# A change to a kernel

A Trainium2 kernel in Tile for eight cores. Each change is traced through the code before it is run; then its result is given, and at the end why.

## The inputs

From the reference program:

~~~python
kernel_name = 'mk_flamingo_gated_d1_seqx_r4_ba3ac8'
~~~

The reference program's inputs, by name, type and shape, before any split over the cores:

~~~text
x: bfloat16 [32, 128, 512]
ctx_2048: bfloat16 [32, 128, 512]
g_xattn: bfloat16 [1]
g_ffn: bfloat16 [1]
L0_xattn_Wq: bfloat16 [128, 128]
L0_xattn_bq: bfloat16 [128]
L0_xattn_Wk: bfloat16 [128, 128]
L0_xattn_bk: bfloat16 [128]
L0_xattn_Wv: bfloat16 [128, 128]
L0_xattn_bv: bfloat16 [128]
L0_ffn_rms_weight: bfloat16 [512]
L0_ffn_router_w: bfloat16 [512, 8]
L0_ffn_w_gate: bfloat16 [8, 512, 256]
L0_ffn_w_up: bfloat16 [8, 512, 256]
L0_ffn_w_down: bfloat16 [8, 256, 512]
L0_ffn_sw_gate: bfloat16 [512, 256]
L0_ffn_sw_up: bfloat16 [512, 256]
L0_ffn_sw_down: bfloat16 [256, 512]
~~~

## The kernel

This version passes the check below.

~~~python
import numpy as np
import ml_dtypes
import concourse.tile as tile
from concourse import mybir
A = mybir.AluOpType
AF = mybir.ActivationFunctionType
BF = mybir.dt.bfloat16
F32 = mybir.dt.float32
I32 = mybir.dt.int32
U32 = mybir.dt.uint32
ET = mybir.EngineType
AX = mybir.AxisListType
NB = 4
NE = 8
T = 64
BOUND = 64.0 * 4.0
def input_shard_spec():
    eight = ("core_a", "core_b", "hbm")
    return {"x": (eight, None, None), "ctx_2048": (eight, None, None)}
class Op:
    __slots__ = ("eng", "dur", "deps", "fn", "prio", "acq", "rel", "end", "start", "n", "lag", "use")
class Sched:
    HOP, SELF = 0.2, 0.1
    def __init__(self, res):
        self.t = dict(PE=8.8, ACT=8.8, DVE=8.8, POOL=8.8)
        self.free = {k: [0.0] * n for k, n in res.items()}
        self.held = {}
        self.ops, self.last = [], {}
    def op(self, eng, dur, deps, fn, prio, acq=None, rel=None, lag=0.0, use=None):
        o = Op()
        o.use = use
        o.eng, o.dur, o.fn, o.prio, o.acq, o.rel, o.lag = eng, dur, fn, prio, acq, rel, lag
        o.deps = [d for d in deps if d is not None]
        o.end = o.start = None
        o.n = len(self.ops)
        self.ops.append(o)
        return o
    def load(self, t):
        o = Op()
        o.eng, o.end = "DMA", t
        return o
    def est(self, o):
        t = 0.0
        for d in o.deps:
            if d.end is None:
                return None
            t = max(t, d.end + (self.SELF if d.eng == o.eng else self.HOP))
        if o.acq is not None and o.acq not in self.held:
            f = [x for x in self.free[o.acq[0]] if x is not None]
            if not f:
                return None
            t = max(t, min(f) + self.HOP)
        return t + o.lag
    def run(self):
        todo = list(self.ops)
        while todo:
            best = {}
            for o in todo:
                e = self.est(o)
                if e is not None:
                    engs = self.t if o.eng == "ALL" else (o.eng,)
                    at = max(e, max(self.t[k] for k in engs)) if o.eng != "ALL" else e
                    best.setdefault(o.eng, []).append((at, o))
            pick = None
            for eng, c in best.items():
                t0 = min(at for at, _ in c)
                now = max(t0, self.t[eng]) if eng != "ALL" else t0
                at, o = min(((at, o) for at, o in c if at <= now + 1e-6),
                            key=lambda z: ((z[1].prio(now) if callable(z[1].prio) else z[1].prio), z[1].n))
                if pick is None or at < pick[0]:
                    pick = (at, o)
            assert pick is not None, [(o.eng, o.n) for o in todo]
            at, o = pick
            todo.remove(o)
            r = None
            if o.acq is not None:
                if o.acq not in self.held:
                    fr = self.free[o.acq[0]]
                    i = min((x, i) for i, x in enumerate(fr) if x is not None)[1]
                    fr[i] = None
                    self.held[o.acq] = i
                r = self.held[o.acq]
            elif o.rel is not None or o.use is not None:
                r = self.held[o.rel if o.rel is not None else o.use]
            dur = o.dur * (1.5 if o.eng == "PE" and at < 30 else 1.0)
            o.start, o.end = at, at + dur
            o.fn(r)
            if o.rel is not None:
                self.free[o.rel[0]][self.held.pop(o.rel)] = o.end
            if o.eng == "ALL":
                for k in self.t:
                    self.t[k] = max(self.t[k], at) + 0.3
            else:
                self.t[o.eng] = o.end
                self.last[o.eng] = o
def _consts():
    p = np.arange(128)
    ident = np.eye(128, dtype=np.float32)
    ipad = np.zeros((128, 2, 4, 32), np.float32)
    for g in range(2):
        for j in range(4):
            for d in range(16):
                ipad[64 * g + 16 * j + d, g, j, d] = 1.0
    ones = np.ones((128, 128), np.float32)
    blk = (p[:, None] // 32 == np.arange(4)[None, :]).astype(np.float32)
    aug = (p % 32 == 16).astype(np.float32)[:, None]
    iota = np.tile(np.arange(8, dtype=np.float32)[None, :], (128, 1))
    return np.concatenate([ident, ipad.reshape(128, 256), ones, blk, aug, iota], axis=1)
def kernel(tc, ins, outs):
    nc = tc.nc
    out = outs[0]
    x, ctx = ins["x"], ins["ctx_2048"]
    ctab = _consts()
    NCONST = ctab.shape[1]
    table = nc.inline_tensor(ctab.astype(ml_dtypes.bfloat16))
    from contextlib import ExitStack
    with ExitStack() as es:
        cp = es.enter_context(tc.sbuf_pool(name="const", bufs=1))
        wk = es.enter_context(tc.sbuf_pool(name="work", bufs=2))
        pp = es.enter_context(tc.psum_pool(name="psum", bufs=1))
        Sb = [pp.tile([128, 2, 512], F32, name=f"S{i}") for i in range(2)]
        Ob = pp.tile([128, 4, 4, 17], F32, name="O")
        Gb = [pp.tile([128, 512], F32, name=f"G{i}") for i in range(2)]
        Db = pp.tile([128, 512], F32, name="D")
        def ctile(shape, dt, name):
            return cp.tile(shape, dt, name=name)
        cst = ctile([128, NCONST], BF, "cst")
        xs = [ctile([128, 512], BF, f"xs{b}") for b in range(NB)]
        cs = [ctile([128, 512], BF, f"cs{b}") for b in range(NB)]
        wqkv = [ctile([128, 128], BF, f"w{n}") for n in "qkv"]
        bqk = ctile([128, 2], BF, "bqk")
        bv = ctile([128, 1], BF, "bv")
        gts = ctile([128, 2], BF, "gts")
        rmsw = ctile([128, 4], BF, "rmsw")
        rw = ctile([128, 4, NE], BF, "rw")
        dma = nc.sync.dma_start
        with nc.allow_non_contiguous_dma("small vectors"):
            dma(out=xs[0][:], in_=x[0])
            dma(out=cst[:], in_=table[:, :])
            dma(out=wqkv[1][:], in_=ins["L0_xattn_Wk"][:, :])
            dma(out=cs[0][:], in_=ctx[0])
            dma(out=wqkv[0][:], in_=ins["L0_xattn_Wq"][:, :])
            for i, n in enumerate("qk"):
                dma(out=bqk[:, i:i + 1], in_=ins[f"L0_xattn_b{n}"][:].unsqueeze(1))
            dma(out=wqkv[2][:], in_=ins["L0_xattn_Wv"][:, :])
            dma(out=xs[1][:], in_=x[1])
            dma(out=cs[1][:], in_=ctx[1])
            dma(out=gts[:, 0:1], in_=ins["g_xattn"][:].partition_broadcast(128))
            dma(out=gts[:, 1:2], in_=ins["g_ffn"][:].partition_broadcast(128))
            dma(out=bv[:], in_=ins["L0_xattn_bv"][:].unsqueeze(1))
            dma(out=rmsw[:], in_=ins["L0_ffn_rms_weight"][:].rearrange("(k p) -> p k", p=128))
            dma(out=rw[:], in_=ins["L0_ffn_router_w"][:, :].rearrange("(k p) e -> p k e", p=128))
        for b in range(2, NB):
            dma(out=xs[b][:], in_=x[b])
            dma(out=cs[b][:], in_=ctx[b])
        wg, wu, wd = [None] * 9, [None] * 9, [None] * 9
        order = [8] + list(range(8))
        for e in order:
            wg[e] = ctile([128, 4, 256], BF, f"wg{e}")
            wu[e] = ctile([128, 4, 256], BF, f"wu{e}")
            wd[e] = ctile([128, 2, 512], BF, f"wd{e}")
            sg = ins["L0_ffn_sw_gate"][:, :] if e == 8 else ins["L0_ffn_w_gate"][e]
            su = ins["L0_ffn_sw_up"][:, :] if e == 8 else ins["L0_ffn_w_up"][e]
            sd = ins["L0_ffn_sw_down"][:, :] if e == 8 else ins["L0_ffn_w_down"][e]
            dma(out=wg[e][:], in_=sg.rearrange("(k p) f -> p k f", p=128))
            dma(out=wu[e][:], in_=su.rearrange("(k p) f -> p k f", p=128))
            dma(out=wd[e][:], in_=sd.rearrange("(k p) f -> p k f", p=128))
        ident = cst[:, 0:128]
        ipad = cst[:, 128:384].rearrange("p (g c) -> p g c", g=2)
        ones = cst[:, 384:512]
        blk = cst[:, 512:516]
        augc = cst[:, 516:517]
        iota8 = cst[:, 517:525]
        mhalf = ctile([128, 1], F32, "mhalf")
        warm = ctile([128, 1], F32, "warm")
        nc.vector.memset(mhalf[:], -0.5)
        nc.scalar.activation(warm[:], mhalf[:], AF.Exp)
        xn = [ctile([128, 512], BF, f"xn{b}") for b in range(NB)]
        qT = [ctile([128, 2, 512], BF, f"qT{b}") for b in range(NB)]
        kT = [ctile([128, 2, 512], BF, f"kT{b}") for b in range(NB)]
        va = [ctile([128, 4, 8, 17], BF, f"va{b}") for b in range(NB)]
        x1 = [ctile([128, 512], F32, f"x1_{b}") for b in range(NB)]
        On = [ctile([128, 4, 128], BF, f"On{b}") for b in range(NB)]
        hn = [ctile([128, 512], BF, f"hn{b}") for b in range(NB)]
        hT = [ctile([128, 4, 128], BF, f"hT{b}") for b in range(NB)]
        wde = [ctile([128, NE], BF, f"wde{b}") for b in range(NB)]
        aT = [ctile([128, 9, 2, 128], BF, f"aT{b}") for b in range(NB)]
        qkmax = ctile([128, 2, NB, 2], F32, "qkmax")
        wqT = ctile([128, 2, 128], BF, "wqT")
        wkT = ctile([128, 2, 128], BF, "wkT")
        wvT = ctile([128, 128], BF, "wvT")
        qkb = ctile([128, 4], F32, "qkb")
        gt = ctile([128, 2], F32, "gt")
        gbv = ctile([128, 1], F32, "gbv")
        augf = ctile([128, 1], F32, "augf")
        blkf = ctile([128, 4], F32, "blkf")
        sch = Sched(dict(S=2, G=2, D=1, O=1, P=8, a0=8))
        op = sch.op
        L = {}
        for i, n in enumerate(["x0", "cst", "wk", "c0", "wq", "bqk", "bqk", "wv", "x1", "c1", "gts", "gts", "bv", "rmsw", "rw", "x2", "c2", "x3", "c3"]):
            L[n] = sch.load(10.9 + 0.4 * i)
        for i, e in enumerate(order):
            for j, n in enumerate(("wg", "wu", "wd")):
                L[n, e] = sch.load(18.5 + 0.72 * (3 * i + j))
        nop = lambda r: None
        mm = nc.tensor.matmul
        V = nc.vector
        small = lambda shape, tag, dt=F32, bufs=2: wk.tile(shape, dt, tag=tag, name=tag, bufs=bufs)
        S0 = 0.5
        def w_mm(wt, i, ncol):
            rhs = cst[:, 128:384] if ncol == 256 else ident
            o1 = op("PE", 0.13, [L["cst"], L["w" + "qkv"[i]]], lambda r: mm(Gb[r][:, 0:ncol], lhsT=wqkv[i][:], rhs=rhs, start=True, stop=True), S0, acq=("G", "w", i))
            dst = wt[:].rearrange("p a b -> p (a b)") if ncol == 256 else wt[:]
            return op("ACT", 0.27, [o1], lambda r: nc.scalar.copy(dst, Gb[r][:, 0:ncol]), S0, rel=("G", "w", i))
        wk_ok = w_mm(wkT, 1, 256)
        wq_ok = w_mm(wqT, 0, 256)
        def qkb_mm(r):
            for i in range(2):
                for g in range(2):
                    mm(Db[:, 2 * i + g:2 * i + g + 1], lhsT=ipad[:, g, :], rhs=bqk[:, i:i + 1], start=True, stop=True)
        def qkb_fin(r):
            V.tensor_copy(augf[:], augc)
            V.tensor_copy(blkf[:], blk)
            V.tensor_copy(qkb[:], Db[:, 0:4])
            V.tensor_scalar(qkb[:, 2:4], qkb[:, 2:4], augf[:, 0:1], None, op0=A.add)
        o = op("PE", 0.1, [L["cst"], L["bqk"]], qkb_mm, S0, acq=("D", "b"))
        qkb_ok = op("DVE", 0.5, [o], qkb_fin, S0, rel=("D", "b"))
        wv_ok = w_mm(wvT, 2, 128)
        o = op("ACT", 0.1, [L["gts"]], lambda r: nc.scalar.activation(gt[:], gts[:], AF.Tanh), 1.5)
        gt_ok = op("DVE", 0.1, [o, L["bv"]], lambda r: V.tensor_scalar(gbv[:], bv[:], gt[:, 0:1], None, op0=A.mult), 1.5)
        def blank(b, prio):
            def f(r):
                nc.gpsimd.memset(va[b][:, :, :, 16:17], 1.0)
                nc.gpsimd.memset(On[b][:], 0.0)
            def f2(r):
                for t in (hn, hT, wde):
                    nc.gpsimd.memset(t[b][:], 0.0)
            o = op("POOL", 0.6, [L["x%d" % b]], f, prio)
            return op("POOL", 0.9, [o], f2, prio + 3)
        def prep(b, prio, act):
            z = {}
            def f1(r):
                z["st"], z["mv"], z["ve"], z["rs"] = small([128, 6], "st1"), small([128, 2], "mv1"), small([128, 1], "ve1"), small([128, 1], "rs1")
                V.bn_stats(z["st"][:], xs[b][:])
            o = op("DVE", 0.6, [L["x%d" % b]], f1, prio)
            o = op("DVE", 0.08, [o], lambda r: V.bn_aggr(z["mv"][:], z["st"][:]), prio)
            o = op("DVE", 0.07, [o], lambda r: V.tensor_scalar(z["ve"][:], z["mv"][:, 1:2], 1e-5, None, op0=A.add), prio)
            o = op("POOL", 0.5, [o], lambda r: nc.gpsimd.tensor_tensor(z["rs"][:], z["ve"][:], mhalf[:], A.pow), 0)
            xn_ok = op("DVE", 0.33, [o], lambda r: V.tensor_scalar(xn[b][:], xs[b][:], z["mv"][:, 0:1], z["rs"][:, 0:1], op0=A.subtract, op1=A.mult), prio)
            z["blank"] = blank(b, prio)
            ok = {}
            def proj(which, g, on_act):
                wt, src, dst, c0 = (wqT, xn[b], qT[b], 0) if which == "q" else (wkT, cs[b], kT[b], 2)
                dep = [wq_ok, xn_ok] if which == "q" else [wk_ok, L["c%d" % b]]
                key = ("G", "p", b, which, g)
                o = op("PE", 0.27, dep, lambda r: mm(Gb[r][:], lhsT=wt[:, g, :], rhs=src[:], start=True, stop=True), prio, acq=key)
                bias = qkb[:, c0 + g:c0 + g + 1]
                if on_act:
                    ok[which, g] = op("ACT", 0.57, [o, qkb_ok], lambda r: nc.scalar.activation(dst[:, g, :], Gb[r][:], AF.Identity, bias=bias), prio, rel=key)
                else:
                    ok[which, g] = op("DVE", 0.66, [o, qkb_ok], lambda r: V.tensor_scalar(dst[:, g, :], Gb[r][:], bias, None, op0=A.add), prio, rel=key)
            proj("k", 0, act)
            proj("q", 0, act)
            proj("k", 1, False)
            proj("q", 1, False)
            key = ("G", "p", b, "v")
            def fv_(r):
                for kc in range(4):
                    mm(Gb[r][:, kc * 128:kc * 128 + 128], lhsT=cs[b][:, kc * 128:kc * 128 + 128], rhs=wvT[:], start=True, stop=True)
            o = op("PE", 0.27, [wv_ok, L["c%d" % b]], fv_, prio, acq=key)
            ok["v"] = op("DVE", 0.6, [o, z["blank"]], lambda r: V.tensor_copy(va[b][:, :, :, 0:16], Gb[r][:].rearrange("p (k h d) -> p k h d", k=4, h=8)), prio, rel=key)
            def am(i, t):
                return lambda r: V.tensor_reduce(out=qkmax[:, i, b, :], in_=t[:], axis=AX.X, op=A.max, apply_absolute_value=True)
            ok["mx"] = [op("DVE", 1.14, [ok["k", 0], ok["k", 1]], am(1, kT[b]), prio),
                        op("DVE", 1.14, [ok["q", 0], ok["q", 1]], am(0, qT[b]), prio)]
            return ok
        flags = {}
        def bound(b, deps, prio):
            prod, bm = ctile([128, 2], F32, f"prod{b}"), ctile([1, 1], F32, f"bm{b}")
            flag = ctile([1, 1], I32, f"flag{b}")
            flags[b] = flag
            key = ("G", "bd", b)
            def f2(r):
                for j in range(4):
                    mm(Gb[r][0:1, j * 2:j * 2 + 2], lhsT=blkf[:, j:j + 1], rhs=prod[:], start=True, stop=True)
            o = op("DVE", 0.08, deps, lambda r: V.tensor_tensor(prod[:], qkmax[:, 0, b, :], qkmax[:, 1, b, :], A.mult), prio)
            o = op("PE", 0.15, [o, qkb_ok], f2, prio, acq=key)
            o = op("DVE", 0.08, [o], lambda r: V.tensor_reduce(out=bm[:], in_=Gb[r][0:1, 0:8], axis=AX.X, op=A.max), prio, rel=key)
            return op("DVE", 0.08, [o], lambda r: V.tensor_scalar(flag[:], bm[:], BOUND, None, op0=A.is_gt), prio)
        def true_max(b):
            mx = small([128, 2, 4, 4], "mx")
            for g in range(2):
                for qc in range(4):
                    for j in range(4):
                        ps = Sb[j % 2][:, (j // 2) % 2, :]
                        mm(ps, lhsT=qT[b][32 * j:32 * j + 32, g, qc * 128:qc * 128 + 128], rhs=kT[b][32 * j:32 * j + 32, g, :], start=True, stop=True)
                        V.reduce_max(mx[:, g, qc, j:j + 1], ps, axis=AX.X)
            for g in range(2):
                ps = Sb[0][:, g, :]
                for qc in range(4):
                    nm = small([128, 4, 32], "nm", BF)
                    V.memset(nm[:], 0.0)
                    V.tensor_scalar(nm[:, :, 16:17], mx[:, g, qc, :].unsqueeze(2), -1.0, None, op0=A.mult)
                    mm(ps[:, qc * 128:qc * 128 + 128], lhsT=nm[:].rearrange("p a b -> p (a b)"), rhs=ident, start=True, stop=True)
                V.tensor_tensor(qT[b][:, g, :], qT[b][:, g, :], ps, A.add)
        Pt = {}
        scored = {}
        def score_mm(h, s):
            u, r, hh = h // 8, h // 2 % 4, h % 2
            b, g = divmod(u, 2)
            for i in range(2):
                j = 2 * hh + i
                mm(Sb[s][:, i, :], lhsT=kT[b][32 * j:32 * j + 32, g, r * 128:r * 128 + 128], rhs=qT[b][32 * j:32 * j + 32, g, :], start=True, stop=True)
        def exp_(h, s):
            nc.scalar.activation(Pt[h][:], Sb[s][:], AF.Exp, scale=0.25)
        def guard(bs):
            def f(r):
                fvs = [nc.values_load(flags[b][0:1, 0:1], min_val=0, max_val=1) for b in bs]
                for b, fv in zip(bs, fvs):
                    with tc.If(fv > 0):
                        true_max(b)
                        if b == 0:
                            for h in sorted(scored, key=lambda h: h not in Pt):
                                score_mm(h, scored[h])
                                if h in Pt:
                                    exp_(h, scored[h])
            return f
        preps = {0: prep(0, 0.9, True)}
        flag_ok = {0: bound(0, preps[0]["mx"], 0.2)}
        guards = {0: op("ALL", 0.0, [flag_ok[0]], guard([0]), 0, lag=0.4)}
        for b in range(1, NB):
            preps[b] = prep(b, 3.0 if b == 1 else 5.0 + b, False)
            flag_ok[b] = bound(b, preps[b]["mx"], 3.0)
        exps, avs, on_ok = {}, {}, {}
        def ffn_waits(now):
            return any(o.end is None and o.prio >= 4 and o.eng == "PE" and (lambda e: e is not None and e <= now)(sch.est(o)) for o in bulk)
        bulk = []
        def score_prio(now):
            s = sch.free["S"]
            ok = [x for x in s if x is not None]
            pair = len(ok) == 2 and max(ok) + sch.HOP <= now
            lastS = getattr(sch.last.get("PE"), "prio", None) is score_prio
            if pair or lastS or sch.t["ACT"] < now + 0.25 or not ffn_waits(now):
                return 0.5
            return 9.0
        for h in range(64):
            u, r, hh = h // 8, h // 2 % 4, h % 2
            b, g = divmod(u, 2)
            if h == 16:
                guards[1] = op("ALL", 0.0, [flag_ok[1], exps[13]], guard([1]), 0, lag=0.1)
            if h == 32:
                guards[2] = guards[3] = op("ALL", 0.0, [flag_ok[2], flag_ok[3], exps[29]], guard([2, 3]), 0, lag=0.1)
            def f_s(r_, h=h):
                if guards[0].end is None:
                    scored[h] = r_
                score_mm(h, r_)
            def f_e(r_, h=h):
                Pt[h] = small([128, 2, 512], "P", BF, bufs=8)
                exp_(h, r_)
            def f_a(r_, h=h, u=u, r=r, hh=hh, b=b, g=g):
                P = Pt.pop(h)
                for i in range(2):
                    j = 2 * hh + i
                    for qc in range(4):
                        first = h % 8 == 0 and i == 0 and qc == 0
                        last = h % 8 == 7 and i == 1 and qc == 3
                        mm(Ob[:, qc, j, :], lhsT=P[:, i, qc * 128:qc * 128 + 128], rhs=va[b][:, r, 4 * g + j, :], start=first, stop=last, skip_group_check=True)
            pk = preps[b]
            o = op("PE", 0.30, [pk["k", g], pk["q", g], exps.get(h - 2)] + ([guards[b]] if b else []), f_s, score_prio, acq=("S", h))
            o2 = op("POOL", 0.0, [], nop, 0) if False else None
            exps[h] = op("ACT", 0.91, [o], f_e, 1.0, rel=("S", h))
            prev = avs.get(h - 1)
            avs[h] = op("PE", 0.21, [exps[h], pk["v"], guards[0], prev if h % 8 else None, avs.get(h - 8)], f_a, 1.0, acq=("O", u))
            if h % 8 == 7:
                rc = {}
                def f_r(r_, rc=rc):
                    rc["t"] = small([128, 4, 4], "rc")
                    V.reciprocal(rc["t"][:], Ob[:, :, :, 16])
                def f_n(r_, rc=rc, b=b, g=g):
                    V.tensor_tensor(On[b][:, :, 64 * g:64 * g + 64].rearrange("p q (h d) -> p q h d", h=4), Ob[:, :, :, 0:16],
                                    rc["t"][:].unsqueeze(3).to_broadcast([128, 4, 4, 16]), A.mult)
                o = op("DVE", 0.17, [avs[h]], f_r, 0.5)
                on_ok[u] = op("DVE", 0.34, [o], f_n, 0.5, rel=("O", u))
        a_ok, x1_ok = {}, {}
        def unit(u):
            b, g = divmod(u, 2)
            rs_ = slice(64 * g, 64 * g + 64)
            tk = rs_
            c = 0.6 + 0.01 * u
            z = {}
            key = ("G", "t1", u)
            def f_t1(r):
                for qc in range(4):
                    mm(Gb[r][:, qc * 128:qc * 128 + 128], lhsT=On[b][:, qc, :], rhs=ident, start=True, stop=True)
            def f_x1(r):
                V.scalar_tensor_tensor(x1[b][rs_, :], Gb[r][rs_, :], gt[rs_, 0:1], xs[b][rs_, :], op0=A.mult, op1=A.add)
            def f_bn(r):
                z["st"], z["mv"], z["ve"], z["rs"] = small([128, 6], "st2"), small([128, 2], "mv2"), small([128, 1], "ve2"), small([128, 1], "rs2")
                V.bn_stats(z["st"][rs_, :], x1[b][rs_, :])
            o = op("PE", 0.27, [on_ok[u], gt_ok], f_t1, c, acq=key)
            x_ok = op("DVE", 0.66, [o], f_x1, c, rel=key)
            o = op("DVE", 0.6, [x_ok], f_bn, c)
            o = op("DVE", 0.08, [o], lambda r: V.bn_aggr(z["mv"][rs_, :], z["st"][rs_, :]), c)
            o = op("DVE", 0.07, [o], lambda r: V.tensor_scalar(z["ve"][rs_, :], z["mv"][rs_, 1:2], 1.0 + 1e-6, 1e-11, op0=A.mult, op1=A.add), c)
            o = op("POOL", 0.5, [o], lambda r: nc.gpsimd.tensor_tensor(z["rs"][rs_, :], z["ve"][rs_, :], mhalf[rs_, :], A.pow), 0)
            h_ok = op("DVE", 0.45, [o, preps[b]["v"]], lambda r: V.tensor_scalar(hn[b][rs_, :], x1[b][rs_, :], z["mv"][rs_, 0:1], z["rs"][rs_, 0:1], op0=A.subtract, op1=A.mult), c)
            if g == 1:
                x1_ok[b] = op("DVE", 0.33, [h_ok], lambda r: V.tensor_scalar(x1[b][:], x1[b][:], gbv[:, 0:1], None, op0=A.add), 8)
            key2 = ("G", "t2", u)
            def f_t2(r):
                for kc in range(4):
                    mm(Gb[r][:, kc * 64:kc * 64 + 64], lhsT=hn[b][:, kc * 128:kc * 128 + 128], rhs=ident[:, tk], start=True, stop=True)
            def f_hT(r):
                V.tensor_tensor(hT[b][:, :, tk], Gb[r][:, 0:256].rearrange("p (k t) -> p k t", k=4), rmsw[:].unsqueeze(2).to_broadcast([128, 4, 64]), A.mult)
            o = op("PE", 0.14, [h_ok], f_t2, c, acq=key2)
            hT_ok = op("DVE", 0.34, [o, L["rmsw"]], f_hT, c, rel=key2)
            key3 = ("G", "lg", u)
            def f_lg(r):
                for kc in range(4):
                    mm(Gb[r][:, 0:8], lhsT=hT[b][:, kc, :], rhs=rw[:, kc, :], start=(kc == 0), stop=(kc == 3))
            def f_m8(r):
                for n, w, dt in (("m8", 8, F32), ("ix", 8, U32), ("ixf", 8, F32), ("d", 4, F32), ("oh", 8, F32)):
                    z[n] = small([128, w], n, dt)
                V.max(z["m8"][rs_, :], Gb[r][rs_, 0:8])
            o = op("PE", 0.1, [hT_ok, L["rw"]], f_lg, c, acq=key3)
            m_ok = op("DVE", 0.08, [o], f_m8, c, use=key3)
            i_ok = op("DVE", 0.08, [m_ok], lambda r: V.max_index(z["ix"][rs_, :], z["m8"][rs_, :], Gb[r][rs_, 0:8]), c, rel=key3)
            o = op("DVE", 0.07, [m_ok], lambda r: V.tensor_tensor(z["d"][rs_, 0:1], z["m8"][rs_, 0:1], z["m8"][rs_, 1:2], A.subtract), c)
            o = op("ACT", 0.1, [o], lambda r: nc.scalar.activation(z["d"][rs_, 1:2], z["d"][rs_, 0:1], AF.Tanh, scale=0.5), 0)
            i_ok = op("DVE", 0.07, [i_ok], lambda r: V.tensor_copy(z["ixf"][rs_, 0:2], z["ix"][rs_, 0:2]), c)
            o1 = op("DVE", 0.07, [o], lambda r: V.tensor_scalar(z["d"][rs_, 2:3], z["d"][rs_, 1:2], 0.25, 0.25, op0=A.mult, op1=A.add), c)
            o2 = op("DVE", 0.07, [o], lambda r: V.tensor_scalar(z["d"][rs_, 3:4], z["d"][rs_, 1:2], -0.25, 0.25, op0=A.mult, op1=A.add), c)
            def f_oh(r):
                V.tensor_scalar(z["oh"][rs_, :], iota8[rs_, :], z["ixf"][rs_, 0:1], z["d"][rs_, 2:3], op0=A.is_equal, op1=A.mult)
            def f_oh2(r):
                z["oh2"] = small([128, 8], "oh2")
                V.tensor_scalar(z["oh2"][rs_, :], iota8[rs_, :], z["ixf"][rs_, 1:2], z["d"][rs_, 3:4], op0=A.is_equal, op1=A.mult)
            o1 = op("DVE", 0.13, [o1, i_ok], f_oh, c)
            o2 = op("DVE", 0.13, [o2, i_ok], f_oh2, c)
            o = op("DVE", 0.07, [o1, o2], lambda r: V.tensor_tensor(wde[b][rs_, :], z["oh"][rs_, :], z["oh2"][rs_, :], A.add), c)
            def f_D(r):
                z["D"] = small([128, NE, T], "Dg", BF)
                nc.gpsimd.tensor_tensor(z["D"][:], ident[:, tk].unsqueeze(1).to_broadcast([128, NE, T]), wde[b][:].unsqueeze(2).to_broadcast([128, NE, T]), A.mult)
            o = op("POOL", 1.0, [o], f_D, 0.5)
            key4 = ("G", "wb", u)
            o = op("PE", 0.27, [o], lambda r: mm(Gb[r][:], lhsT=ones, rhs=z["D"][:].rearrange("p e t -> p (e t)"), start=True, stop=True), c, acq=key4)
            def f_wb(r):
                z["wb"] = small([128, NE, T], "wb", BF, bufs=3)
                nc.scalar.copy(z["wb"][:].rearrange("p e t -> p (e t)"), Gb[r][:])
            wb_ok = op("ACT", 0.57, [o], f_wb, 0.5, rel=key4)
            for es_ in ([8], [0, 1], [2, 3], [4, 5], [6, 7]):
                n = len(es_)
                key = ("G", "gu", u, es_[0])
                y = {}
                def f_gu(r, es_=es_):
                    G = Gb[r][:].rearrange("p (w e f t) -> p w e f t", w=2, e=2, f=2)
                    for ei, e in enumerate(es_):
                        for wi, w in enumerate((wg[e], wu[e])):
                            for fc in range(2):
                                for kc in range(4):
                                    mm(G[:, wi, ei, fc, :], lhsT=w[:, kc, fc * 128:fc * 128 + 128], rhs=hT[b][:, kc, tk], start=(kc == 0), stop=(kc == 3))
                gs = lambda r, i, n=n: Gb[r][:, 256 * i:256 * i + 128 * n]
                f2 = lambda t, n=n: t[:, 0:n].rearrange("p e f t -> p (e f t)")
                def f_th(r, y=y, gs=gs, f2=f2):
                    y["th"] = small([128, 2, 2, T], "th", BF, bufs=3)
                    nc.scalar.activation(f2(y["th"]), gs(r, 0), AF.Tanh, scale=0.5)
                def f_s(r, y=y, gs=gs, f2=f2):
                    y["s"] = small([128, 2, 2, T], "s", BF, bufs=3)
                    V.scalar_tensor_tensor(f2(y["s"]), f2(y["th"]), 1.0, gs(r, 0), op0=A.add, op1=A.mult)
                p = 4.0 + 0.02 * u
                o = op("PE", 0.53 * n, [hT_ok] + [L[w, e] for e in es_ for w in ("wg", "wu")], f_gu, p, acq=key)
                bulk.append(o)
                o = op("ACT", 0.26 if n == 2 else 0.16, [o], f_th, 0.5, use=key)
                o = op("DVE", 0.34 if n == 2 else 0.2, [o], f_s, 0.55, use=key)
                if es_[0] == 8:
                    def f_a8(r, y=y, gs=gs):
                        V.scalar_tensor_tensor(aT[b][:, 8, :, tk], y["s"][:, 0], 0.5, gs(r, 1).rearrange("p (f t) -> p f t", f=2), op0=A.mult, op1=A.mult)
                    a_ok[u, 8] = op("DVE", 0.2, [o], f_a8, 0.55, rel=key)
                else:
                    def f_a0(r, y=y, gs=gs, f2=f2):
                        y["a0"] = small([128, 2, 2, T], "a0", BF, bufs=8)
                        V.tensor_tensor(f2(y["a0"]), f2(y["s"]), gs(r, 1), A.mult)
                    def f_w(r, y=y, e0=es_[0]):
                        nc.gpsimd.tensor_tensor(aT[b][:, e0:e0 + 2, :, tk], y["a0"][:], z["wb"][:, e0:e0 + 2, :].unsqueeze(2).to_broadcast([128, 2, 2, T]), A.mult)
                    o = op("DVE", 0.34, [o], f_a0, 0.55, rel=key)
                    o = op("POOL", 0.63, [o, wb_ok], f_w, 1.0)
                    for e in es_:
                        a_ok[u, e] = o
        def finish(b, Dn, c0, n):
            ob = small([128, n], f"ob{n}", BF)
            every = small([128, 8, n], f"every{n}", BF)
            V.scalar_tensor_tensor(ob[:], Dn, gt[:, 1:2], x1[b][:, c0:c0 + n], op0=A.mult, op1=A.add)
            return ob, every
        def send(b, ob, every, c0, n):
            with tc.collective(replica_groups=[list(range(8))], shared_outs=[every[:]], sems=1) as cc:
                (recv,) = cc.sems
                inc = cc.remote_dma_broadcast_einops(every[:], ob[:], remote_sem=recv, repeat="R p f -> S p R f")
                cc.wait_inc(recv, inc, acquire=[every[:]])
            nc.sync.dma_start(out=out[:, :, c0:c0 + n].rearrange("(r j) c l -> j c r l", j=NB)[b], in_=every[:])
        def batch_down(b):
            halves = ((0, 512),) if b < NB - 1 else ((0, 256), (256, 256))
            for hi, (c0, n) in enumerate(halves):
                key = ("D" if hi == 0 else "G", "dn", b, hi)
                cnt = [0]
                ds = []
                for e in order:
                    def f(r, e=e, c0=c0, n=n, cnt=cnt, key=key):
                        D = Db if key[0] == "D" else Gb[r]
                        for fc in range(2):
                            mm(D[:, 0:n], lhsT=aT[b][:, e, fc, :], rhs=wd[e][:, fc, c0:c0 + n], start=(cnt[0] == 0), stop=(cnt[0] == 17))
                            cnt[0] += 1
                    o = op("PE", 0.53 * n / 512, [a_ok[2 * b, e], a_ok[2 * b + 1, e], L["wd", e]], f, 4.0 + 0.02 * (2 * b + 1) + 0.01 + 0.001 * hi, acq=key)
                    bulk.append(o)
                    ds.append(o)
                z = {}
                def f_fin(r, z=z, c0=c0, n=n, key=key):
                    z["ob"], z["ev"] = finish(b, (Db if key[0] == "D" else Gb[r])[:, 0:n], c0, n)
                def f_send(r, z=z, c0=c0, n=n):
                    send(b, z["ob"], z["ev"], c0, n)
                o = op("DVE", 0.66 * n / 512, ds + [x1_ok[b]], f_fin, 0.5, rel=key)
                op("POOL", 0.1, [o], f_send, 2.0)
        for u in range(8):
            unit(u)
            if u % 2 == 1:
                batch_down(u // 2)
        with tc.manual_schedule(engines={ET.PE, ET.Activation, ET.DVE, ET.Pool}):
            sch.run()
        for o in sch.ops:
            assert o.end is not None
        print("MODEL", {k: round(v, 1) for k, v in sch.t.items()}, [(u, round(exps[8 * u].start, 1)) for u in range(8)], [round(guards[b].start, 1) for b in range(4)])
~~~

## The check

Each version is built for the chip and then run in the instruction-level simulator with its race detector on. The run must end, and the outputs must be finite and agree with the reference within bounds. A version can fail by a data race, a semaphore race, a deadlock, NaN or inf, wrong values, a read of memory that it has not written, or a refusal by the build. The simulator fills memory that was never written with NaN and refuses most reads of bytes that still belong to an earlier tile. Tile gives a tile its slot at its first write; tiles of one tag take their slots in the order in which the code first writes them, while other ready work may be reordered; a deadlock over slots is found when the kernel is built. The race detector takes semaphore waits and drains, with what follows from them, as order. Queue order serves between TensorE's matmuls and transposes, except in the row-tile case below; on another engine it does not order a compute instruction's write after an earlier compute instruction's read, whatever the distance. It also counts as data races, when nothing orders them, two engines on one PSUM bank and 32-partition quadrant, reads included; two matmuls from different row tiles of one tiling mode into one bank and quadrant; and two Pool instructions in which different Q7 cores both read or both write the same 16 partitions, the cores being counted from each operand's start partition. A wait on an engine's compute instruction covers its earlier compute instructions. Most reads of SBUF or PSUM bytes last written under another tensor's name are refused, padding included.

## Change 1, to the kernel above

~~~diff
--- before.py
+++ after.py
@@ -205,7 +205,7 @@
         nop = lambda r: None
         mm = nc.tensor.matmul
         V = nc.vector
-        small = lambda shape, tag, dt=F32, bufs=2: wk.tile(shape, dt, tag=tag, name=tag, bufs=bufs)
+        small = lambda shape, tag, dt=F32, bufs=4: wk.tile(shape, dt, tag=tag, name=tag, bufs=bufs)
         S0 = 0.5
         def w_mm(wt, i, ncol):
             rhs = cst[:, 128:384] if ncol == 256 else ident
@@ -237,12 +237,13 @@
                     nc.gpsimd.memset(t[b][:], 0.0)
             o = op("POOL", 0.6, [L["x%d" % b]], f, prio)
             return op("POOL", 0.9, [o], f2, prio + 3)
+        after = [None]
         def prep(b, prio, act):
             z = {}
             def f1(r):
                 z["st"], z["mv"], z["ve"], z["rs"] = small([128, 6], "st1"), small([128, 2], "mv1"), small([128, 1], "ve1"), small([128, 1], "rs1")
                 V.bn_stats(z["st"][:], xs[b][:])
-            o = op("DVE", 0.6, [L["x%d" % b]], f1, prio)
+            o = op("DVE", 0.6, [L["x%d" % b], after[-1]], f1, prio)
             o = op("DVE", 0.08, [o], lambda r: V.bn_aggr(z["mv"][:], z["st"][:]), prio)
             o = op("DVE", 0.07, [o], lambda r: V.tensor_scalar(z["ve"][:], z["mv"][:, 1:2], 1e-5, None, op0=A.add), prio)
             o = op("POOL", 0.5, [o], lambda r: nc.gpsimd.tensor_tensor(z["rs"][:], z["ve"][:], mhalf[:], A.pow), 0)
@@ -251,7 +252,7 @@
             ok = {}
             def proj(which, g, on_act):
                 wt, src, dst, c0 = (wqT, xn[b], qT[b], 0) if which == "q" else (wkT, cs[b], kT[b], 2)
-                dep = [wq_ok, xn_ok] if which == "q" else [wk_ok, L["c%d" % b]]
+                dep = [wq_ok, xn_ok] if which == "q" else [wk_ok, L["c%d" % b], after[-1]]
                 key = ("G", "p", b, which, g)
                 o = op("PE", 0.27, dep, lambda r: mm(Gb[r][:], lhsT=wt[:, g, :], rhs=src[:], start=True, stop=True), prio, acq=key)
                 bias = qkb[:, c0 + g:c0 + g + 1]
@@ -267,7 +268,7 @@
             def fv_(r):
                 for kc in range(4):
                     mm(Gb[r][:, kc * 128:kc * 128 + 128], lhsT=cs[b][:, kc * 128:kc * 128 + 128], rhs=wvT[:], start=True, stop=True)
-            o = op("PE", 0.27, [wv_ok, L["c%d" % b]], fv_, prio, acq=key)
+            o = op("PE", 0.27, [wv_ok, L["c%d" % b], after[-1]], fv_, prio, acq=key)
             ok["v"] = op("DVE", 0.6, [o, z["blank"]], lambda r: V.tensor_copy(va[b][:, :, :, 0:16], Gb[r][:].rearrange("p (k h d) -> p k h d", k=4, h=8)), prio, rel=key)
             def am(i, t):
                 return lambda r: V.tensor_reduce(out=qkmax[:, i, b, :], in_=t[:], axis=AX.X, op=A.max, apply_absolute_value=True)
@@ -329,8 +330,7 @@
         flag_ok = {0: bound(0, preps[0]["mx"], 0.2)}
         guards = {0: op("ALL", 0.0, [flag_ok[0]], guard([0]), 0, lag=0.4)}
         for b in range(1, NB):
-            preps[b] = prep(b, 3.0 if b == 1 else 5.0 + b, False)
-            flag_ok[b] = bound(b, preps[b]["mx"], 3.0)
+            preps[b] = None
         exps, avs, on_ok = {}, {}, {}
         def ffn_waits(now):
             return any(o.end is None and o.prio >= 4 and o.eng == "PE" and (lambda e: e is not None and e <= now)(sch.est(o)) for o in bulk)
@@ -346,10 +346,14 @@
         for h in range(64):
             u, r, hh = h // 8, h // 2 % 4, h % 2
             b, g = divmod(u, 2)
-            if h == 16:
-                guards[1] = op("ALL", 0.0, [flag_ok[1], exps[13]], guard([1]), 0, lag=0.1)
-            if h == 32:
-                guards[2] = guards[3] = op("ALL", 0.0, [flag_ok[2], flag_ok[3], exps[29]], guard([2, 3]), 0, lag=0.1)
+            if h in (0, 10, 24):
+                nb = {0: 1, 10: 2, 24: 3}[h]
+                after.append(exps.get(h - 1))
+                preps[nb] = prep(nb, 3.0, False)
+                flag_ok[nb] = bound(nb, preps[nb]["mx"], 2.0)
+                after.pop()
+            if h in (16, 32, 48):
+                guards[b] = op("ALL", 0.0, [flag_ok[b], exps[h - 3]], guard([b]), 0, lag=0.1)
             def f_s(r_, h=h):
                 if guards[0].end is None:
                     scored[h] = r_
@@ -439,13 +443,13 @@
             o2 = op("DVE", 0.13, [o2, i_ok], f_oh2, c)
             o = op("DVE", 0.07, [o1, o2], lambda r: V.tensor_tensor(wde[b][rs_, :], z["oh"][rs_, :], z["oh2"][rs_, :], A.add), c)
             def f_D(r):
-                z["D"] = small([128, NE, T], "Dg", BF)
+                z["D"] = small([128, NE, T], "Dg", BF, bufs=3)
                 nc.gpsimd.tensor_tensor(z["D"][:], ident[:, tk].unsqueeze(1).to_broadcast([128, NE, T]), wde[b][:].unsqueeze(2).to_broadcast([128, NE, T]), A.mult)
             o = op("POOL", 1.0, [o], f_D, 0.5)
             key4 = ("G", "wb", u)
             o = op("PE", 0.27, [o], lambda r: mm(Gb[r][:], lhsT=ones, rhs=z["D"][:].rearrange("p e t -> p (e t)"), start=True, stop=True), c, acq=key4)
             def f_wb(r):
-                z["wb"] = small([128, NE, T], "wb", BF, bufs=3)
+                z["wb"] = small([128, NE, T], "wb", BF, bufs=8)
                 nc.scalar.copy(z["wb"][:].rearrange("p e t -> p (e t)"), Gb[r][:])
             wb_ok = op("ACT", 0.57, [o], f_wb, 0.5, rel=key4)
             for es_ in ([8], [0, 1], [2, 3], [4, 5], [6, 7]):
@@ -478,7 +482,7 @@
                     a_ok[u, 8] = op("DVE", 0.2, [o], f_a8, 0.55, rel=key)
                 else:
                     def f_a0(r, y=y, gs=gs, f2=f2):
-                        y["a0"] = small([128, 2, 2, T], "a0", BF, bufs=8)
+                        y["a0"] = small([128, 2, 2, T], "a0", BF, bufs=12)
                         V.tensor_tensor(f2(y["a0"]), f2(y["s"]), gs(r, 1), A.mult)
                     def f_w(r, y=y, e0=es_[0]):
                         nc.gpsimd.tensor_tensor(aT[b][:, e0:e0 + 2, :, tk], y["a0"][:], z["wb"][:, e0:e0 + 2, :].unsqueeze(2).to_broadcast([128, 2, 2, T]), A.mult)
@@ -487,8 +491,8 @@
                     for e in es_:
                         a_ok[u, e] = o
         def finish(b, Dn, c0, n):
-            ob = small([128, n], f"ob{n}", BF)
-            every = small([128, 8, n], f"every{n}", BF)
+            ob = small([128, n], f"ob{n}", BF, bufs=2)
+            every = small([128, 8, n], f"every{n}", BF, bufs=2)
             V.scalar_tensor_tensor(ob[:], Dn, gt[:, 1:2], x1[b][:, c0:c0 + n], op0=A.mult, op1=A.add)
             return ob, every
         def send(b, ob, every, c0, n):
~~~

### Trace

1. Hunks in order.
 - `small` default `bufs` goes from 2 to 4. This touches every "work" tag without its own `bufs`.
 - `after = [None]` is added. `f1`, the k projections and `fv_` take `after[-1]` as a model dependency.
 - The early loop now sets `preps[b] = None` for b = 1..3.
 - In the h loop, h = 0, 10, 24 create prep and bound for batches 1, 2, 3 at priorities 3.0 and 2.0. Guards come at h = 16, 32, 48, one batch each.
 - "Dg" gets 3 slots, "wb" goes from 3 to 8, "a0" from 8 to 12.
 - `ob{n}` and `every{n}` are pinned to 2.

2. Does any name get used before it exists? At h=0, `exps.get(-1)` is None. It is appended, read as `after[-1]`, filtered by `if d is not None`, then popped. At h=10 the entry is `exps[9]` and at h=24 it is `exps[23]`, both already created. `pk = preps[b]` first sees b=1 at h=16 (set at h=0), b=2 at h=32 (set at h=10), b=3 at h=48 (set at h=24). `guard([b])` reads `flags[b]`, filled by `bound`. `unit` runs after the loop, so `preps[b]["v"]` is a real op. The final print needs `guards[0..3]`, and all four exist. `nb` does not disturb `b`.

3. Space in bytes per partition.
 - const: cst 1056, xs and cs 8192, wqkv 768, five small loads 192, expert weights 27 × 2048 = 55296, xn 4096, qT and kT 16384, va 4 × 1088 = 4352, x1 8192, On, hn, hT 12288, wde 128, aT 4 × 4608 = 18432, the transposed weights 1280, remaining vectors about 700. About 131.3 thousand.
 - work: P 16384, a0 12 × 512 = 6144, th and s 3072, Dg 3072, wb 8192, ob512 2048, every512 16384, ob256 1024, every256 8192, rc, mx, nm and fourteen 32-byte tags at four slots 3584. Sum 68096.
 - Total about 199.4 thousand. The Trainium skill's SBUF page gives about 208 KiB usable, so about 13 KiB remain. PSUM tiles are unchanged.

4. Can the Python scheduler meet its assert `pick is not None`? The resources that ops acquire are S, G, D and O. Each projection takes G and gives it back after an evacuation that needs only `qkb_ok`. `fv_` gives it back after a copy that needs `z["blank"]`, a Pool op that depends only on the x load. No prep holder needs a second G. The last batch's second half holds one G across all its matmuls, as before, and gate/up still has the other. The new edges go from `exps[9]` to prep 2 and from `exps[23]` to prep 3; those feed scores 32 and 48, so no cycle appears.

5. Does the emitted order overrun the 8 P slots? The model never acquires the "P" resource, so P[h+8] emitted before the attention-value matmul of h can deadlock, if that matmul waits for work queued behind the exp of P[h+8].
 - At the start, `avs` wait for `guards[0]`. Batch 0 keeps priority 0.9 and its bound 0.2, while preps 2 and 3 no longer fill DVE there, so guard 0 should not move much later.
 - At h=32, `avs[32]` needs `preps[2]["v"]`. Its matmul depends on `wv_ok`, the c2 load and `exps[9]`, not on `xn`, so it can go before the q projections. Its DVE copy precedes the two `tensor_reduce` ops in op number at equal priority. Scores of batch 2 wait for `guards[2]`, which waits for those reductions. So v is expected before P[32], not eight exps later.
 - Batch 3 goes likewise: 24 exps separate `exps[23]` from h=48. The Pool blank has no `after` edge and can run early, before expert multiplications crowd Pool.
 - No exact emission is available by hand, so a small residue of doubt stays.

6. Other slot tags.
 - "th" and "s" live only while their G key is held, at most two at once against three slots.
 - "wb" has 8 tiles for 8 units, so none waits. "st1" has 4 tiles for 4 preps.
 - "a0" may run three units ahead of Pool instead of two. "Dg" is consumed by a priority 0.6 matmul.
 - `every512` keeps two slots for three batches, as the old default gave. Every slot count is equal to or larger than before.

7. Is a tile read before its writer, now that preps come late? `va` is blanked in `f`, and `f2` follows it; v depends on `f2`. `On`, `hn`, `hT` and `wde` are zeroed in those same ops, and `h_ok` depends on `preps[b]["v"]`, while `On` is written only after `avs`, which need v. `qkmax[:, :, b, :]` is written by both reductions before `bound` reads it. All zeroing precedes use.

8. Guards. The guards at 16, 32, 48 depend on `exps[13]`, `exps[29]`, `exps[45]`, so two scored pairs may be in `Sb` without their exp when `true_max` would overwrite them. The first two had this gap before; the third is new. It bites only when a flag is 1, that is, when the bound exceeds 256. The data values are not printed. The same flags governed the earlier guards, batch 3 included, with `exps[29]` at the same kind of gap, so no new trigger is introduced.

9. Pool cores. Prep's pow reads `mhalf[:]` from partition 0, while unit 1's pow reads `mhalf[64:128]`, whose partitions 64–79 fall to core 0 rather than core 4. Prep 3's pow can now come after unit 1's. Is it ordered? Prep 3's pow waits for DVE's `ve1`. Unit 1's `hn` op on DVE (priority 0.61) waits for unit 1's pow and outranks prep's 3.0, so it normally precedes `ve1`, and that chain orders the pair. If prep's `ve1` slips into the half microsecond before `hn`, only the builder's own waits could order them. The printed lines do not decide that. Preps 2 and 3 ran at low priority before and were also free to interleave with units.

10. New operands: none is introduced on any engine; the same instructions move in order, and semaphores come from their traced accesses. The PSUM bank users are the same tiles.

11. Weighing. No certain fault was found. The possible ones are a slot cycle on P (step 5) and an unordered Pool pair on `mhalf` (step 9). The riskiest moved access is batch 3's v feeding `va[3]`, closed by `avs[h]` depending on `pk["v"]` and by the guard waiting for later DVE work. The forecast is a pass.

Verdict before the run: it passes the check (chance of passing: 77 in 100).

### Result

The version passed the check.

## Why change 1 passed

A near version deadlocked:

~~~text
concourse.bass_interp.DeadlockException: Deadlock detected!
Tile wb_2311 (needed by I-2312, InstTensorCopy from kernel.py::453) is waiting for a slot of tag 'wb' (without tag= or offset=, a tile's tag is its name) of pool 'work' (bufs=3); all of that tag's slots are held by wb_1507, wb_1920, wb_2173.
If the tiles on a line above must be live at the same time, raise bufs= for their tag or give some of them another tag.
Core 0, ins I-2325, InstActivation from kernel.py::316 deadlocked waiting for instruction I-2312, InstTensorCopy from kernel.py::453 to start in instruction I-2325
[cut]
~~~

From that version to this one:

~~~diff
--- before.py
+++ after.py
@@ -206,5 +206,5 @@
         mm = nc.tensor.matmul
         V = nc.vector
-        small = lambda shape, tag, dt=F32, bufs=2: wk.tile(shape, dt, tag=tag, name=tag, bufs=bufs)
+        small = lambda shape, tag, dt=F32, bufs=4: wk.tile(shape, dt, tag=tag, name=tag, bufs=bufs)
         S0 = 0.5
         def w_mm(wt, i, ncol):
@@ -444,5 +444,5 @@
             o = op("DVE", 0.07, [o1, o2], lambda r: V.tensor_tensor(wde[b][rs_, :], z["oh"][rs_, :], z["oh2"][rs_, :], A.add), c)
             def f_D(r):
-                z["D"] = small([128, NE, T], "Dg", BF)
+                z["D"] = small([128, NE, T], "Dg", BF, bufs=3)
                 nc.gpsimd.tensor_tensor(z["D"][:], ident[:, tk].unsqueeze(1).to_broadcast([128, NE, T]), wde[b][:].unsqueeze(2).to_broadcast([128, NE, T]), A.mult)
             o = op("POOL", 1.0, [o], f_D, 0.5)
@@ -450,5 +450,5 @@
             o = op("PE", 0.27, [o], lambda r: mm(Gb[r][:], lhsT=ones, rhs=z["D"][:].rearrange("p e t -> p (e t)"), start=True, stop=True), c, acq=key4)
             def f_wb(r):
-                z["wb"] = small([128, NE, T], "wb", BF, bufs=3)
+                z["wb"] = small([128, NE, T], "wb", BF, bufs=8)
                 nc.scalar.copy(z["wb"][:].rearrange("p e t -> p (e t)"), Gb[r][:])
             wb_ok = op("ACT", 0.57, [o], f_wb, 0.5, rel=key4)
@@ -483,5 +483,5 @@
                 else:
                     def f_a0(r, y=y, gs=gs, f2=f2):
-                        y["a0"] = small([128, 2, 2, T], "a0", BF, bufs=8)
+                        y["a0"] = small([128, 2, 2, T], "a0", BF, bufs=12)
                         V.tensor_tensor(f2(y["a0"]), f2(y["s"]), gs(r, 1), A.mult)
                     def f_w(r, y=y, e0=es_[0]):
@@ -492,6 +492,6 @@
                         a_ok[u, e] = o
         def finish(b, Dn, c0, n):
-            ob = small([128, n], f"ob{n}", BF)
-            every = small([128, 8, n], f"every{n}", BF)
+            ob = small([128, n], f"ob{n}", BF, bufs=2)
+            every = small([128, 8, n], f"every{n}", BF, bufs=2)
             V.scalar_tensor_tensor(ob[:], Dn, gt[:, 1:2], x1[b][:, c0:c0 + n], op0=A.mult, op1=A.add)
             return ob, every
~~~

The place most likely to break is the tag "wb". Each of the eight units writes one such tile in `f_wb` on ACT at model priority 0.5, and its last readers are the Pool multiplies `f_w`. Those need `a0`, which hangs on the gate/up matmuls at `4.0 + 0.02 * u`. Nothing in the model counts "wb" slots; `Sched` limits only what an op acquires, and no op acquires them. Under `tc.manual_schedule` ACT keeps the emitted order.

The near version had `bufs=3`. Its message says wb_2311, written by I-2312, found all slots held by wb_1507, wb_1920 and wb_2173, and that activation I-2325 waited behind I-2312. Likely the `f_w` that would free a slot needed work queued behind that copy; the message does not print the rest of the cycle. Now `bufs=8` gives eight slots for `for u in range(8)`, so no "wb" write ever waits, in any order. That rule comes from the code and the message.

The kernel before the change also had `bufs=3`. There preps 2 and 3 ran at `5.0 + b`, below gate/up, so the emitted order likely let early `f_w` ops precede the fourth tile. At 3.0 preps now outrank gate/up, which likely delays `f_w`.

On a chip. No chip run of this version is shown, and a pass in the simulator leaves that open.

The trace in hindsight. The forecast was right. Step 6 decided it: '"wb" has 8 tiles for 8 units, so none waits', although step 11 ranked P and `mhalf` above it. Recounted, 131328 plus 68096 is 199424 bytes and leaves about 13,400, as step 3 says. Step 5 rested on an expected emission order that was not computed, and step 9 on the builder's waits. The pass settles both for this schedule: no P deadlock at the build, and no reported race on `mhalf` in the simulator. Step 8's gap at `exps[45]` stands in the passing version; it matters only when a flag is 1, and the result does not show that case run.

To carry over. When a change reprioritises work in a hand-emitted schedule whose model does not count a tag's slots, compare that tag's `bufs` with the tiles that can be live before their last readers are emitted. One slot per tile removes the dependence on order.
